# A change to a kernel

A Trainium2 kernel in raw Bass. Each change is traced through the code before it is run; then its result is given, and at the end why.

## The inputs

From the reference program:

~~~python
kernel_name = 'mk_sandwich_d2_jaxref_r8_48b1c0'
~~~

The reference program's inputs, by name, type and shape:

~~~text
L0_attn_x: float32 [2, 1024, 128]
L0_attn_mem: float32 [64, 128]
L0_attn_wq: float32 [128, 128]
L0_attn_wk: float32 [128, 128]
L0_attn_wv: float32 [128, 128]
L0_attn_wo: float32 [128, 128]
L0_attn_w1: float32 [512, 128]
L0_attn_b1: float32 [512]
L0_attn_w2: float32 [128, 512]
L0_attn_b2: float32 [128]
L0_attn_lin1: float32 [128, 128]
L0_attn_lin2: float32 [128, 128]
L0_attn_alpha: float32 []
L0_attn_theta: float32 []
L0_ffn_router_w: float32 [8, 128]
L0_ffn_Wg: float32 [8, 352, 128]
L0_ffn_Wu: float32 [8, 352, 128]
L0_ffn_Wd: float32 [8, 128, 352]
L1_attn_Wd_q_w: float32 [128, 64]
L1_attn_Wd_q_b: float32 [64]
L1_attn_Wu_q_w: float32 [64, 128]
L1_attn_Wu_q_b: float32 [128]
L1_attn_Wq_r_w: float32 [64, 128]
L1_attn_Wq_r_b: float32 [128]
L1_attn_Wk_r_w: float32 [128, 128]
L1_attn_Wk_r_b: float32 [128]
L1_attn_Wd_kv_w: float32 [128, 64]
L1_attn_Wd_kv_b: float32 [64]
L1_attn_Wu_k_w: float32 [64, 128]
L1_attn_Wu_k_b: float32 [128]
L1_attn_Wu_v_w: float32 [64, 128]
L1_attn_Wu_v_b: float32 [128]
L1_attn_Wo_w: float32 [128, 128]
L1_attn_Wo_b: float32 [128]
L1_ffn_W_r: float32 [128, 128]
L1_ffn_W_k: float32 [128, 128]
L1_ffn_W_v: float32 [128, 128]
L1_ffn_mu_r: float32 [128]
L1_ffn_mu_k: float32 [128]
~~~

## The kernel

This version passes the check below. Parts that the changes do not touch are left out, as marked.

~~~python
from contextlib import ExitStack
import numpy as np
import concourse.bass as bass
from concourse import mybir
F32 = mybir.dt.float32
BF16 = mybir.dt.bfloat16
U32 = mybir.dt.uint32
ALU = mybir.AluOpType
ACT = mybir.ActivationFunctionType
AX = mybir.AxisListType
P = 128
B, S, D = 2, 1024, 128
# ... lines 13 to 17 left out
TT = TOK // P
# ... lines 19 to 23 left out
E, TOPK, I = 8, 2, 352
IC = [(0, 128), (128, 128), (256, 96)]
NH1, DH1 = 16, 8
DC = 64
NB = 512
# ... lines 29 to 38 left out
def offsets(pack):
    at, out = 0, {}
# ... lines 41 to 51 left out
def build(nc, packA, packB, packC, x_in, mem, out):
# ... lines 53 to 56 left out
    with ctx:
# ... lines 58 to 69 left out
        ident = w("ident")
        idb = sb("idb", [P, P], BF16)
        X = sb("X", [P, TT, D])
        Y = sb("Y", [P, TT, D])
        epsc = sb("epsc", [P, 1])
        ps = ctx.enter_context(nc.psum_tensor("ps", [P, 8, NB], F32))
# ... lines 76 to 88 left out
def norm_statistics(dve, chain, src, tiles, stats, mv):
    for t in range(tiles):
        last = chain.add(dve.bn_stats(stats[:, t, :], src[:, t, :]))
# ... lines 92 to 95 left out
def residual_norm(nc, sem, ident, ps, X, Y, XNT, epsc, tag, out=None):
    with ExitStack() as c:
# ... lines 98 to 105 left out
        xn_ready, turned, stored = sem(tag + "xn_ready"), sem(tag + "turned"), sem(tag + "stored")
# ... lines 107 to 159 left out
def first_layer(nc, sem, w, ident, idb, ps, X, Y, epsc, WA, WB, packA, packB, x_in, mem,
                loaded_a, loaded_b, loaded_x):
    SCALE = 1.0 / float(np.sqrt(DH0).astype(np.float32))
    with ExitStack() as c0:
# ... lines 164 to 170 left out
        with ExitStack() as c:
# ... lines 172 to 189 left out
            xn_ready, turned, xt_ready = sem("l0_xn_ready"), sem("l0_turned"), sem("l0_xt_ready")
# ... lines 191 to 195 left out
            with nc.Block() as block:
# ... lines 197 to 252 left out
                def _(act):
# ... lines 254 to 262 left out
                    for j in range(5):
# ... lines 264 to 269 left out
                        for h in (0, 1):
                            act.activation(KM[:, h, NB * j:NB * j + n], ps[:, 4 + j % 2, 0:n], ACT.Copy,
                                           scale=w("headmask")[:, h:h + 1]).then_inc(k_out, 1)
# ... lines 273 to 322 left out
            with nc.Block() as block:
                @block.tensor
                def _(pe):
                    pe.wait_ge(cast, 4)
                    for s in range(T0 + 2):
# ... lines 328 to 369 left out
                        if t < T0:
# ... lines 371 to 380 left out
                            for h in range(NH0):
                                hs = slice(DH0 * h, DH0 * (h + 1))
                                ins = pe.matmul(ps[hs, OB, 0:P], V[0:WIN, t + 1, hs], PTB[:, h, :], start=False, stop=True,
                                                tile_position=(0, DH0 * h))
# ... lines 385 to 393 left out
                def _(act):
                    for s in range(T0 + 1):
# ... lines 396 to 410 left out
                        if 0 <= g < T0:
# ... lines 412 to 414 left out
                            act.activation(hT[:, :, :], ps[:, HB, :].rearrange("p (k n) -> p k n", k=HC), ACT.Copy,
                                           scale=0.5).then_inc(q["ht_out"], 1)
# ... lines 417 to 422 left out
                        if 0 <= g < T0:
# ... lines 424 to 426 left out
                            act.activation(errT[:, :], ps[:, EB, P:2 * P], ACT.Copy).then_inc(q["errt_ready"], 1)
                        if t < T0:
# ... lines 429 to 431 left out
                            act.activation(Osb[:, :], ps[:, OB, 0:P], ACT.Copy).then_inc(q["osb_ready"], 1)
                @block.vector
                def _(dve):
                    dve.wait_ge(x_in_ready, 16)
                    for s in range(T0 + 1):
                        t, g = s, s - 1
                        if t < T0:
                            dve.wait_ge(q["s_ready"], t + 1)
# ... lines 440 to 442 left out
                            for k in range(2):
                                dve.tensor_reduce(nmax[:, t % 2, 2 * k:2 * k + 2], ps[:, SB[k], 0:2 * KW].rearrange("p (h k) -> p h k", h=2),
                                                  AX.X, ALU.max, negate=True).then_inc(q["nmax_ready"], 1)
                            dve.wait_ge(q["nmax_ready"], 2 * (t + 1))
                            dve.tensor_scalar(nbias[:, :], nmax[:, t % 2, :], SCALE, None, ALU.mult).then_inc(q["nbias_ready"], 1)
                        if 0 <= g < T0:
# ... lines 449 to 452 left out
                            dve.scalar_tensor_tensor(out=H2[:, :], in0=Th[:, :], scalar=1.0, in1=ps[:, ZB, :],
                                                     op0=ALU.add, op1=ALU.mult).then_inc(q["h_ready"], 1)
                            dve.wait_ge(q["h_ready"], g + 1)
                            dve.scalar_tensor_tensor(out=U[:, :], in0=Th[:, :], scalar=1.0, in1=H2[:, :],
                                                     op0=ALU.subtract, op1=ALU.mult).then_inc(q["u_done"], 1)
                        if t < T0:
                            dve.wait_ge(q["p_ready"], NH0 * (t + 1))
                            dve.reciprocal(rinv[:, :], rowsum[:, :]).then_inc(q["sum_e"], 1)
# ... lines 461 to 463 left out
                            dve.tensor_copy(rwide[:, :, :], rinv[:, :].unsqueeze(2).to_broadcast([P, NH0, DH0])).then_inc(q["rwide_ready"], 1)
                            dve.wait_ge(q["pt_ready"], NH0 * (t + 1))
                            dve.tensor_copy(PTA[:, :, :], ps[:, SB[0], :].rearrange("p (k n) -> p k n", k=NH0)).then_inc(q["pta_out"], 1)
                        if 0 <= g < T0:
# ... lines 468 to 475 left out
                            dve.scalar_tensor_tensor(out=W2[:, :], in0=Th[:, :], scalar=2.0, in1=U[:, :],
                                                     op0=ALU.mult, op1=ALU.subtract).then_inc(q["w_done"], 1)
                        if t < T0:
                            dve.wait_ge(q["osb_ready"], t + 1)
                            dve.tensor_tensor(OT[:, P * t:P * (t + 1)], Osb[:, :], ps[:, OB, P:2 * P], ALU.mult).then_inc(q["ot_ready"], 1)
                        if 0 <= g < T0:
# ... lines 482 to 486 left out
                            dve.scalar_tensor_tensor(out=dz[:, :], in0=W2[:, :], scalar=2.0, in1=ps[:, ZB, :],
                                                     op0=ALU.add, op1=ALU.mult).then_inc(q["dz_ready"], 1)
# ... lines 489 to 497 left out
        updated_mlp(nc, sem, w, ident, ps, XT, OT, dzsum, errsum, G1, G2, Y, loaded_b)
def updated_mlp(nc, sem, w, ident, ps, XT, OT, dzsum, errsum, G1, G2, Y, loaded_b):
    with ExitStack() as c:
# ... lines 501 to 515 left out
        g_psum, tanh_ready, mg_ready, turned, y_ready = (sem("um_g_psum"), sem("um_tanh_ready"), sem("um_mg_ready"),
# ... lines 517 to 520 left out
        with nc.Block() as block:
            @block.vector
            def _(dve):
# ... lines 524 to 534 left out
                dve.scalar_tensor_tensor(out=w1n[:, :], in0=G1, scalar=nth[:, 2:3], in1=w1k[:, :],
                                         op0=ALU.mult, op1=ALU.add).then_inc(new_ready, 1)
                dve.wait_ge(bsum_ready, 1)
                dve.scalar_tensor_tensor(out=b1n[:, :], in0=ps[:, 0, 0:HC], scalar=nth[:, 2:3], in1=b1k[:, :],
                                         op0=ALU.mult, op1=ALU.add).then_inc(new_ready, 1)
                dve.scalar_tensor_tensor(out=b2n[:, :], in0=ps[:, 0, HC:HC + 1], scalar=nth[:, 0:1], in1=b2k[:, :],
                                         op0=ALU.mult, op1=ALU.add).then_inc(new_ready, 1)
                dve.wait_ge(g2t_ready, 1)
                dve.scalar_tensor_tensor(out=w2n[:, :], in0=ps[:, 1, :], scalar=nth[:, 1:2], in1=w2k[:, :],
                                         op0=ALU.mult, op1=ALU.add).then_inc(new_ready, 1)
                for j in range(NJ):
# ... lines 546 to 552 left out
                    dve.scalar_tensor_tensor(out=a1[:, :], in0=t1[:, :], scalar=1.0, in1=swaT[:, :],
                                             op0=ALU.add, op1=ALU.mult).then_inc(a_done, 1)
                    dve.wait_ge(tanh_ready, 2 * j + 2)
                    dve.wait_ge(mem_ready, j + 1)
                    dve.scalar_tensor_tensor(out=a2[:, :], in0=t2[:, :], scalar=1.0, in1=memT[:, :],
                                             op0=ALU.add, op1=ALU.mult).then_inc(a_done, 1)
                    dve.wait_ge(a_done, 2 * j + 2)
                    if j:
                        dve.wait_ge(turned, j)
                    dve.tensor_tensor(mg[:, :], a1[:, :], a2[:, :], ALU.add).then_inc(mg_ready, 1)
            @block.tensor
            def _(pe):
# ... lines 565 to 582 left out
                for j in range(NJ):
                    if j:
                        pe.wait_ge(swa_ready, j)
                    pe.matmul(ps[:, 5, :], w("woT"), OT[:, cols[j]:cols[j] + NB], start=True, stop=True).then_inc(swa_psum, 1)
# ... lines 587 to 601 left out
                    ins.then_inc(turned, 1)
# ... lines 603 to 605 left out
            def _(act):
                act.wait_ge(new_ready, 4)
                for j in range(NJ):
# ... lines 609 to 619 left out
                    act.activation(t1[:, :], ps[:, 6, :], ACT.Tanh, scale=0.5).then_inc(tanh_ready, 1)
                    act.wait_ge(g_psum, 2 * j + 2)
                    act.activation(t2[:, :], ps[:, 7, :], ACT.Tanh, scale=0.5).then_inc(tanh_ready, 1)
                    act.wait_ge(turned, j + 1)
                    act.activation(Y[:, 4 * j:4 * j + 4, :], ps[:, 0, :].rearrange("p (t d) -> p t d", d=D), ACT.Copy,
                                   scale=0.5).then_inc(y_ready, 1)
                act.wait_ge(y_ready, NJ)
def wait(eng, sem, value):
    if isinstance(value, int) and value <= 0:
        return
    eng.wait_ge(sem, value)
def experts(nc, sem, w, ident, ps, XNT, Y, loaded_b, WC, packC, loaded_c):
    with ExitStack() as c:
# ... lines 633 to 639 left out
        with nc.Block() as block:
# ... lines 641 to 650 left out
            def _(act):
                act.wait_ge(d_ready, 1)
                act.activation(ee[:, :, :], dd[:, :, :], ACT.Exp).then_inc(e_ready, 1)
# ... lines 654 to 682 left out
        gu_ready, silu_ready, h_ready, turned, ht_out, down_done, y_out, staged, padded = (
            sem("ex_" + n) for n in "gu_ready silu_ready h_ready turned ht_out down_done y_out staged padded".split())
# ... lines 685 to 688 left out
        with nc.Block() as block:
            @block.tensor
            def _(pe):
# ... lines 692 to 709 left out
                def body(i, first, last):
                    for u in range(U):
# ... lines 712 to 719 left out
                        ins.then_inc(turned, 1)
# ... lines 721 to 727 left out
            def _(act):
# ... lines 729 to 732 left out
                def out_of_psum(i, u):
                    wait(act, turned, U * i + u + 1)
                    wait(act, down_done, U * i + u - 1)
                    act.activation(hT[:, u % 2, :, :], ps[:, TB + u % 2, 0:3 * P].rearrange("p (k n) -> p k n", k=3),
                                   ACT.Copy).then_inc(ht_out, 1)
                def body(i, first):
                    for u in range(U):
                        silu(i, u)
                        if not (first and u == 0):
# ... lines 742 to 747 left out
            def _(dve):
                dve.wait_ge(padded, 1)
                def tile_out(i, k):
                    wait(dve, down_done, U * i + E * (k + 1))
                    dve.tensor_copy(Y[:, bass.ds(2 * i + k, 1), :], ps[:, YB + k % 2, 0:D].unsqueeze(1)).then_inc(y_out, 1)
                def body(i, first):
                    for u in range(U):
                        wait(dve, silu_ready, U * i + u + 1)
                        wait(dve, turned, U * i + u - 1)
                        wait(dve, staged, 2 * (2 * i + u // E + 1))
                        dve.scalar_tensor_tensor(out=h[:, u % 2, 0:I], in0=ps[:, UB + u % 2, 0:I],
                                                 scalar=cs[:, u // E, u % E:u % E + 1], in1=sg[:, u % 2, :],
                                                 op0=ALU.mult, op1=ALU.mult).then_inc(h_ready, 1)
                        if u == 2 and not first:
# ... lines 762 to 770 left out
            def _(pool):
                pool.memset(h[:, :, I:3 * P], 0.0).then_inc(padded, 1)
                def body(i):
                    for k in range(2):
                        wait(pool, gu_ready, E * (2 * i + k - 1))
                        pool.tensor_copy(xs[:, k, :], XNT[:, bass.ds(P * (2 * i + k), P)]).then_inc(staged, 1)
                        wait(pool, h_ready, E * (2 * i + k - 1))
                        pool.tensor_copy(cs[:, k, :].unsqueeze(1), COMB[:, bass.ds(2 * i + k, 1), :]).then_inc(staged, 1)
# ... lines 779 to 781 left out
def second_attention(nc, sem, w, ident, idb, ps, XNT, Y, loaded_c):
    NG = B * NH1 // 4
    KC = S // P
    SCALE = 1.0 / float(np.sqrt(np.float32(NH1 + DC + DC)))
    NR, MR = 9 * DH1, 96
    KR = MR + 3
    NQ = 3
    with ExitStack() as c0:
        def sb(name, shape, dt=F32):
            return c0.enter_context(nc.sbuf_tensor("sa_" + name, shape, dt))
        VA = sb("VA", [P, NG, KC, 4, DH1 + 1])
        ATT = sb("ATT", [P, B, KC, 4, 4 * DH1])
        parts_q = nc.dram_tensor("parts_q", [NG, 3, 4 * DH1, S], BF16, kind="Internal").ap()
        parts_k = nc.dram_tensor("parts_k", [NG, 3, 4 * DH1, S], BF16, kind="Internal").ap()
        QS, KS = sb("QS", [P, NQ, 4, S], BF16), sb("KS", [P, NQ, 4, S], BF16)
        rows_set, parts_out, att_ready = sem("sa_rows_set"), sem("sa_parts_out"), sem("sa_att_ready")
        with ExitStack() as c:
            def sbi(name, shape, dt=F32):
                return c.enter_context(nc.sbuf_tensor("sp_" + name, shape, dt))
            CT = sbi("CT", [P, NB])
            r1, r2, r3, qk = (sbi(n, [P, NB]) for n in ("r1", "r2", "r3", "qk"))
            rest = sbi("rest", [P, NB])
            SPL = sbi("SPL", [P, 2, 3, NB], BF16)
            ct_psum, ct_ready, q_psum, k_psum, v_psum, q_read, k_read, v_read, dve_done, split = (
                sem("sp_" + n) for n in "ct_psum ct_ready q_psum k_psum v_psum q_read k_read v_read dve_done split".split())
            NJ = TOK // NB
            with nc.Block() as block:
                @block.gpsimd
                def _(pool):
                    pool.memset(VA[:, :, :, :, DH1:DH1 + 1], 1.0).then_inc(rows_set, 1)
                    k = 0
                    for n in range(NQ):
                        for dst, a, b, value in ((QS, 64, MR, 0.0), (KS, 64, MR, 0.0), (KS, MR, KR, 1.0)):
# ... lines 815 to 818 left out
                def _(pe):
                    pe.wait_ge(loaded_c, 16)
                    for j in range(NJ):
                        x = XNT[:, NB * j:NB * (j + 1)]
# ... lines 823 to 844 left out
                def _(dve):
# ... lines 846 to 849 left out
                    for j in range(NJ):
                        pos = slice(NB * (j % 2), NB * (j % 2 + 1))
                        cos, sin = w("cos")[:, pos], w("sin")[:, pos]
                        for k, (bank, psum, read, bs) in enumerate((((1, 2, 3), q_psum, q_read, ("b_uq", "b_qr", "b_qr_sw")),
                                                                    ((4, 5, 6), k_psum, k_read, ("b_uk", "b_kr", "b_kr_sw")))):
                            dve.wait_ge(psum, j + 1)
                            chain.add(dve.scalar_tensor_tensor(out=r1[:, :], in0=ps[:, bank[1], :], scalar=w(bs[1]), in1=cos,
                                                               op0=ALU.add, op1=ALU.mult))
                            then(dve.scalar_tensor_tensor(out=r2[:, :], in0=ps[:, bank[2], :], scalar=w(bs[2]), in1=sin,
                                                          op0=ALU.add, op1=ALU.mult))
                            ins = dve.scalar_tensor_tensor(out=r3[:, :], in0=ps[:, bank[0], :], scalar=w(bs[0]), in1=r1[:, :],
                                                           op0=ALU.add, op1=ALU.add)
                            ins.then_inc(read, 1)
                            dve.wait_ge(read, j + 1)
                            then(dve.tensor_tensor(qk[:, :], r3[:, :], r2[:, :], ALU.add))
                            wait(dve, parts_out, 16 * 8 * j)
                            then(dve.tensor_copy(SPL[:, k, 0, :], qk[:, :]))
                            then(dve.tensor_tensor(rest[:, :], qk[:, :], SPL[:, k, 0, :], ALU.subtract))
                            then(dve.tensor_copy(SPL[:, k, 1, :], rest[:, :]))
                            dve.tensor_tensor(SPL[:, k, 2, :], rest[:, :], SPL[:, k, 1, :], ALU.subtract).then_inc(split, 1)
                            dve.wait_ge(split, 2 * j + k + 1)
                        dve.wait_ge(v_psum, j + 1)
                        b, kc = j // 2, 4 * (j % 2)
                        for n in range(4):
                            ins = dve.tensor_tensor(VA[:, 4 * b:4 * b + 4, kc + n, :, 0:DH1],
                                                    ps[:, 7, P * n:P * (n + 1)].rearrange("p (g h d) -> p g h d", h=4, d=DH1),
                                                    w("b_uv_row").rearrange("p (g h d) -> p g h d", h=4, d=DH1), ALU.add)
                            if n < 3:
                                chain.add(ins)
                        ins.then_inc(v_read, 1)
                    dve.wait_ge(v_read, NJ)
                @block.sync
                def _(sp):
                    for j in range(NJ):
                        b, pos = j // 2, slice(NB * (j % 2), NB * (j % 2 + 1))
                        for k, parts in enumerate((parts_q, parts_k)):
                            sp.wait_ge(split, 2 * j + k + 1)
                            for g in range(4):
                                sp.dma_start(parts[4 * b + g, :, :, pos].rearrange("i f n -> f i n"),
                                             SPL[4 * DH1 * g:4 * DH1 * (g + 1), k, :, :]).then_inc(parts_out, 16)
                    sp.wait_ge(parts_out, 16 * 8 * NJ)
        VG = sb("VG", [P, KC, 4, 32])
        PR = sb("PR", [P, 2, 4, S])
        OU = sb("OU", [P, S])
        MX = sb("MX", [P, 4, KC, 2])
        NM, R1, R2 = sb("NM", [P, KC]), sb("R1", [P, KC]), sb("R2", [P, KC])
        MS = sb("MS", [P, 2, KC, KR], BF16)
        RD = sb("RD", [P, KC, 4])
# ... lines 898 to 927 stand in the diff
                sp.wait_ge(rows_set, 1 + 3 * NQ)
                def stack(g):
                    wait(sp, stacked, 16 * NSTACK * g)
                    if not (isinstance(g, int) and g < NQ):
                        sp.wait_ge(st_ready, item_count(g - NQ, IT - 1))
                    for i in range(3):
                        for j in range(3):
                            r = DH1 * (3 * i + j)
                            for dst, parts, k in ((QS, parts_q, i), (KS, parts_k, j)):
                                src = parts[g, k, :, :] if isinstance(g, int) else parts[bass.ds(g, 1), k, :, :].rearrange("o f n -> (o f) n")
                                sp.dma_start(dst[r:r + DH1, bass.ds(g % NQ, 1), :, :].rearrange("d o h n -> d (o h) n"),
                                             src.rearrange("(h d) n -> d h n", d=DH1)).then_inc(stacked, 16)
                for g in range(NQ):
                    stack(g)
                with sp.Fori(NQ, NG) as g:
                    stack(g)
            @block.gpsimd
            def _(pool):
                pool.memset(VG[:, :, :, :], 0.0).then_inc(zeroed, 1)
# ... lines 947 to 953 stand in the diff
                with pool.Fori(1, NG) as g:
                    values(g)
            @block.tensor
            def _(pe):
                pe.wait_ge(zeroed, 2)
                def row_scores(g, x):
# ... lines 960 to 1077 stand in the diff
                    dve.wait_ge(small_done, base + 1)
                    dve.tensor_copy(MS[:, par, :, MR:MR + 1], NM[:, :].unsqueeze(2)).then_inc(small_done, 1)
                    dve.wait_ge(small_done, base + 2)
                    dve.tensor_tensor(R1[:, :].unsqueeze(2), NM[:, :].unsqueeze(2), MS[:, par, :, MR:MR + 1], ALU.subtract).then_inc(small_done, 1)
                    dve.wait_ge(small_done, base + 3)
                    dve.tensor_copy(MS[:, par, :, MR + 1:MR + 2], R1[:, :].unsqueeze(2)).then_inc(small_done, 1)
# ... lines 1084 to 1106 stand in the diff
                body(0, True, False)
# ... lines 1108 to 1115 stand in the diff
            @block.tensor
            def _(pe):
                for j in range(TT // 4):
                    wait(pe, t_out, j - 1)
                    for n in range(4):
                        b, qt = (4 * j + n) // KC, (4 * j + n) % KC
                        ins = pe.transpose(ps[:, j % 2, P * n:P * (n + 1)], ATT[:, b, qt, :, :].rearrange("p g f -> p (g f)"), ident)
                    ins.then_inc(t_ready, 1)
                    pe.wait_ge(t_out, j + 1)
                    wait(pe, y_ready, j - 1)
                    for n in range(4):
                        ins = pe.matmul(ps[:, 2 + j % 2, P * n:P * (n + 1)], attT[:, j % 2, n, :], w("WoL1"), start=True, stop=True)
                    ins.then_inc(o_ready, 1)
            @block.scalar
            def _(act):
                for j in range(TT // 4):
                    act.wait_ge(t_ready, j + 1)
                    wait(act, o_ready, j - 1)
                    act.activation(attT[:, j % 2, :, :], ps[:, j % 2, :].rearrange("p (t d) -> p t d", d=P), ACT.Copy).then_inc(t_out, 1)
            @block.vector
            def _(dve):
                for j in range(TT // 4):
                    dve.wait_ge(o_ready, j + 1)
                    dve.tensor_tensor(Y[:, 4 * j:4 * j + 4, :], ps[:, 2 + j % 2, :].rearrange("p (t d) -> p t d", d=D),
                                      w("b_o_row").unsqueeze(1).to_broadcast([P, 4, D]), ALU.add).then_inc(y_ready, 1)
                dve.wait_ge(y_ready, TT // 4)
def channel_mix(nc, sem, w, ident, ps, XNT, Y):
    NJ = TOK // NB
    with ExitStack() as c:
        def sb(name, shape, dt=F32):
            return c.enter_context(nc.sbuf_tensor("cm_" + name, shape, dt))
        om = sb("om", [P, 2])
        pr, pk = sb("pr", [P, TOK]), sb("pk", [P, TOK])
        xr, xk = sb("xr", [P, TOK]), sb("xk", [P, TOK])
        r, kr, ka, o = sb("r", [P, 2, NB]), sb("kr", [P, 2, NB]), sb("ka", [P, 2, NB]), sb("o", [P, 2, NB])
        one_minus, shifted, zero, mixed = sem("cm_one_minus"), sem("cm_shifted"), sem("cm_zero"), sem("cm_mixed")
        rk_ready, r_out, k_out, ka_ready, v_ready, o_ready, turned, y_ready = (
            sem("cm_" + n) for n in "rk_ready r_out k_out ka_ready v_ready o_ready turned y_ready".split())
        with nc.Block() as block:
            @block.vector
            def _(dve):
                dve.tensor_scalar(om[:, 0:1], w("mu_r"), -1.0, 1.0, ALU.mult, ALU.add).then_inc(one_minus, 1)
                dve.tensor_scalar(om[:, 1:2], w("mu_k"), -1.0, 1.0, ALU.mult, ALU.add).then_inc(one_minus, 1)
                dve.wait_ge(one_minus, 2)
                dve.wait_ge(zero, 4)
                for b in range(B):
                    for n, dst in enumerate((pr, pk)):
                        dve.tensor_scalar(dst[:, S * b + 1:S * (b + 1)], XNT[:, S * b:S * (b + 1) - 1], om[:, n:n + 1], None,
                                          ALU.mult).then_inc(shifted, 1)
                for b in range(B):
                    for h in range(2):
                        a = S * b + NB * h
                        dve.wait_ge(shifted, 2 * (b + 1))
                        for mu, p, x in (("mu_r", pr, xr), ("mu_k", pk, xk)):
                            dve.scalar_tensor_tensor(out=x[:, a:a + NB], in0=XNT[:, a:a + NB], scalar=w(mu), in1=p[:, a:a + NB],
                                                     op0=ALU.mult, op1=ALU.add).then_inc(mixed, 1)
                for j in range(NJ):
                    dve.wait_ge(k_out, j + 1)
                    wait(dve, v_ready, j - 1)
                    dve.tensor_tensor(ka[:, j % 2, :], kr[:, j % 2, :], kr[:, j % 2, :], ALU.mult).then_inc(ka_ready, 1)
                    dve.wait_ge(v_ready, j + 1)
                    dve.wait_ge(r_out, j + 1)
                    wait(dve, turned, j - 1)
                    dve.tensor_tensor(o[:, j % 2, :], r[:, j % 2, :], ps[:, 4 + j % 2, :], ALU.mult).then_inc(o_ready, 1)
            @block.gpsimd
            def _(pool):
                for b in range(B):
                    for dst in (pr, pk):
                        pool.memset(dst[:, S * b:S * b + 1], 0.0).then_inc(zero, 1)
            @block.tensor
            def _(pe):
                def rk(j):
# ... lines 1188 to 1190 left out
                    pe.matmul(ps[:, j % 2, :], w("W_rT"), xr[:, NB * j:NB * (j + 1)], start=True, stop=True)
                    pe.matmul(ps[:, 2 + j % 2, :], w("W_kT"), xk[:, NB * j:NB * (j + 1)], start=True, stop=True).then_inc(rk_ready, 1)
                rk(0)
                for j in range(NJ):
# ... lines 1195 to 1201 left out
                    for n in range(4):
                        ins = pe.transpose(ps[:, 6 + j % 2, P * n:P * (n + 1)], o[:, j % 2, P * n:P * (n + 1)], ident)
                    ins.then_inc(turned, 1)
            @block.scalar
            def _(act):
                for j in range(NJ):
# ... lines 1208 to 1212 left out
                    act.wait_ge(turned, j + 1)
                    act.activation(Y[:, 4 * j:4 * j + 4, :], ps[:, 6 + j % 2, :].rearrange("p (t d) -> p t d", d=D),
                                   ACT.Copy).then_inc(y_ready, 1)
                act.wait_ge(y_ready, NJ)
def _packed(pack, parts):
    cols = []
    for name, n in pack:
# ... lines 1220 to 1222 left out
        cols.append(full)
    return np.ascontiguousarray(np.concatenate(cols, axis=1))
def _layout(x):
# ... lines 1226 to 1233 left out
    g = {k: np.asarray(v) for k, v in x.items()}
# ... lines 1235 to 1238 left out
    a = {
        "masks": masks, "ones3": ones3,
        "woT": g["L0_attn_wo"].T, "wqT": g["L0_attn_wq"].T, "wkT": g["L0_attn_wk"].T, "wvT": g["L0_attn_wv"].T,
        "ident": np.eye(P, dtype=np.float32),
# ... lines 1243 to 1257 left out
    angle = (np.arange(S, dtype=np.float32)[:, None] * theta[None, :]).astype(np.float64)
# ... lines 1259 to 1261 left out
    q = {k[8:]: v for k, v in g.items() if k.startswith("L1_attn_")}
# ... lines 1263 to 1281 left out
def kernel(**inputs):
    import concourse.bacc as bacc
    from concourse.bass_utils import run_bass_kernel_spmd
    pack_a, pack_b, pack_c = _layout({k: v for k, v in inputs.items() if k not in ("L0_attn_x", "L0_attn_mem")})
# ... lines 1286 to 1294 left out
~~~

## The check

Each version is built for the chip and then run in the instruction-level simulator with its race detector on. The run must end, and the outputs must be finite and agree with the reference within bounds. A version can fail by a data race, a semaphore race, a deadlock, NaN or inf, wrong values, a read of memory that it has not written, or a refusal by the build. The simulator fills memory that was never written with NaN and refuses most reads of bytes that still belong to an earlier tile.

## Change 1, to the kernel above

~~~diff
--- before.py
+++ after.py
@@ -898,30 +898,40 @@
         (st_ready, st_used, pv_done, s_ready, smax_done, ms_ready, stacked, vg_ready, ou_ready, turned, small_done,
          rd_ready, zeroed) = (sem("sm_" + n) for n in
                               "st_ready st_used pv_done s_ready smax_done ms_ready stacked vg_ready ou_ready turned small_done rd_ready zeroed".split())
-        IT = 4 * KC + 4
-        ST, PV = 2, 6
+        SLOTS = 4 * KC
+        IT = SLOTS + 4
+        ST, PV = 4, 6
         NSTACK = 18
+        NQR = S // 4
         def items(last):
             out = []
-            for kc in range(KC):
-                for h in range(4):
-                    out.append(("scores", kc, h))
-                    if kc == 0 and h == 1:
-                        out.append(("maxima", 0, 3))
-                    if kc in (2, 4, 6) and h == 2 and not last:
-                        out.append(("maxima", 1, kc // 2 - 1))
+            for s in range(SLOTS):
+                out.append(("scores", s // 4, s % 4))
+                if s == 2:
+                    out.append(("maxima", 0, 3))
+                if s in (10, 18, 26) and not last:
+                    out.append(("maxima", 1, s // 8 - 1))
             return out
-        def item_count(g, k):
-            return IT * g + 3 + k + 1
-        def bank_of(k):
-            return ST + 2 * ((k + 1) % 2)
+        def item_count(g, k, half=1):
+            return 2 * (IT * g + 3 + k) + half + 1
+        def slot_count(g, s, half=1, last=False):
+            return item_count(g, items(last).index(("scores", s // 4, s % 4)), half)
         def maxima_item(g, h):
             if h == 3:
-                return item_count(g, 2)
+                return item_count(g, 3)
             if isinstance(g, int) and g == 0:
-                return h + 1
-            k = [n for n, it in enumerate(items(False)) if it == ("maxima", 1, h)][0]
-            return item_count(g - 1, k)
+                return 2 * (h + 1)
+            return item_count(g - 1, items(False).index(("maxima", 1, h)))
+        def sums_in_slot(s):
+            if s == 0:
+                return [(1, KC - 2, 3)]
+            if s in (1, 2, 3, 4):
+                return [(1, KC - 1, s - 1)]
+            if s in (6, 7, 8):
+                return [(0, 0, s - 6)]
+            if s == 9:
+                return [(0, 0, 3), (0, 1, 0)]
+            return [(0, (s - 5) // 4, (s - 5) % 4)] if s > 9 else []
         with nc.Block() as block:
             @block.sync
             def _(sp):
@@ -947,7 +957,7 @@
                 pool.memset(MS[:, :, :, :], 0.0).then_inc(zeroed, 1)
                 pool.wait_ge(zeroed, 2)
                 def values(g):
-                    wait(pool, pv_done, KC * g)
+                    wait(pool, pv_done, SLOTS * g)
                     pool.tensor_copy(VG[:, :, :, 0:DH1 + 1],
                                      VA[:, bass.ds(g, 1), :, :, :].rearrange("p o k h d -> p (o k) h d")).then_inc(vg_ready, 1)
                 values(0)
@@ -960,118 +970,120 @@
                     h, qt, par = x // KC, x % KC, g % NQ
                     if x == 0:
                         wait(pe, stacked, 16 * NSTACK * (g + 1))
+                    wait(pe, smax_done, SLOTS * g + x - 1)
                     for n in range(2):
-                        wait(pe, smax_done, 8 * KC * g + 2 * x + n - 1)
-                        pe.matmul(ps[:, n, :], QS[0:MR, bass.ds(par, 1), h, P * qt:P * (qt + 1)].rearrange("p o n -> p (o n)"),
-                                  KS[0:MR, bass.ds(par, 1), h, NB * n:NB * (n + 1)].rearrange("p o n -> p (o n)"),
-                                  start=True, stop=True).then_inc(s_ready, 1)
-                def maxima_rows(g, h, at, bank):
+                        ins = pe.matmul(ps[:, 2 * (x % 2) + n, :], QS[0:MR, bass.ds(par, 1), h, P * qt:P * (qt + 1)].rearrange("p o n -> p (o n)"),
+                                        KS[0:MR, bass.ds(par, 1), h, NB * n:NB * (n + 1)].rearrange("p o n -> p (o n)"),
+                                        start=True, stop=True)
+                    ins.then_inc(s_ready, 1)
+                def maxima_rows(g, h, at):
                     wait(pe, ms_ready, 4 * g + h + 1)
-                    wait(pe, st_used, at - 2)
-                    for qt in range(KC):
-                        ins = pe.matmul(ps[0:KR, bank + qt // 4, P * (qt % 4):P * (qt % 4 + 1)], MS[:, h % 2, qt, :], idb[:, :],
-                                        start=True, stop=True)
-                    ins.then_inc(st_ready, 1)
-                def key_scores(g, kc, h, at, bank):
+                    for n in range(2):
+                        wait(pe, st_used, at + n - 2)
+                        for qt in range(4 * n, 4 * n + 4):
+                            ins = pe.matmul(ps[0:KR, ST + n, P * (qt % 4):P * (qt % 4 + 1)], MS[:, h % 2, qt, :], idb[:, :],
+                                            start=True, stop=True)
+                        ins.then_inc(st_ready, 1)
+                def key_scores(g, kc, h, at):
                     par = g % NQ
                     if kc == 0:
                         wait(pe, st_used, maxima_item(g, h))
-                    wait(pe, st_used, at - 2)
                     for n in range(2):
-                        ins = pe.matmul(ps[:, bank + n, :], KS[0:KR, bass.ds(par, 1), h, P * kc:P * (kc + 1)].rearrange("p o n -> p (o n)"),
-                                        QS[0:KR, bass.ds(par, 1), h, NB * n:NB * (n + 1)].rearrange("p o n -> p (o n)"),
-                                        start=True, stop=True)
-                    ins.then_inc(st_ready, 1)
-                def values(g, kc, n, last=False):
-                    if n == 0:
-                        k = max(m for m, it in enumerate(items(last)) if it[0] == "scores" and it[1] == kc)
-                        wait(pe, st_used, item_count(g, k))
-                        if kc == 0:
-                            wait(pe, vg_ready, g + 1)
-                            wait(pe, rd_ready, 2 * g)
+                        wait(pe, st_used, at + n - 2)
+                        pe.matmul(ps[:, ST + n, :], KS[0:KR, bass.ds(par, 1), h, P * kc:P * (kc + 1)].rearrange("p o n -> p (o n)"),
+                                  QS[0:KR, bass.ds(par, 1), h, NB * n:NB * (n + 1)].rearrange("p o n -> p (o n)"),
+                                  start=True, stop=True).then_inc(st_ready, 1)
+                def values(g, kc, q, last=False):
+                    if q == 0:
+                        wait(pe, st_used, slot_count(g, 4 * kc + 3, 1, last))
+                    if kc == 0:
+                        wait(pe, vg_ready, g + 1)
+                        wait(pe, rd_ready, 4 * (g - 1) + (4 if q > 1 else 2))
                     for h in range(4):
-                        ins = pe.matmul(ps[32 * h:32 * (h + 1), PV + n, :], VG[:, kc, h, :], PR[:, kc % 2, h, NB * n:NB * (n + 1)],
-                                        start=(kc == 0), stop=(kc == KC - 1), tile_position=(0, 32 * h))
-                    if n == 1:
-                        ins.then_inc(pv_done, 1)
-                def turn(g):
-                    wait(pe, ou_ready, g + 1)
-                    for qt in range(KC):
-                        ins = pe.transpose(ps[:, PV + qt // 4, P * (qt % 4):P * (qt % 4 + 1)], OU[:, P * qt:P * (qt + 1)], ident)
+                        ins = pe.matmul(ps[32 * h:32 * (h + 1), PV + q // 2, NQR * (q % 2):NQR * (q % 2 + 1)], VG[:, kc, h, :],
+                                        PR[:, kc % 2, h, NQR * q:NQR * (q + 1)], start=(kc == 0 and q % 2 == 0),
+                                        stop=(kc == KC - 1), tile_position=(0, 32 * h), skip_group_check=True)
+                    ins.then_inc(pv_done, 1)
+                def turn(g, n):
+                    wait(pe, ou_ready, 2 * g + n + 1)
+                    for qt in range(4):
+                        ins = pe.transpose(ps[:, PV + n, P * qt:P * (qt + 1)], OU[:, NB * n + P * qt:NB * n + P * (qt + 1)], ident)
                     ins.then_inc(turned, 1)
                 def body(g, first, last):
+                    s = 0
                     for k, (kind, kc, h) in enumerate(items(last)):
-                        at, bank = item_count(g, k), bank_of(k)
+                        at = item_count(g, k, 0)
                         if kind == "maxima":
-                            maxima_rows(g + kc, h, at, bank)
+                            maxima_rows(g + kc, h, at)
                             continue
-                        key_scores(g, kc, h, at, bank)
+                        if s in (4, 6) and not first:
+                            turn(g - 1, s // 2 - 2)
+                        for back, chunk, q in sums_in_slot(s):
+                            if not (first and back):
+                                values(g - back, chunk, q, last and not back)
+                        key_scores(g, kc, h, at)
                         if not last:
-                            row_scores(g + 1, 4 * kc + h)
-                        if h in (1, 3):
-                            n = h // 2
-                            if kc == 0 and not first:
-                                values(g - 1, KC - 1, n)
-                            if kc > 1:
-                                values(g, kc - 1, n, last)
-                        if (kc, h) == (1, 1) and not first:
-                            turn(g - 1)
-                        if (kc, h) in ((1, 3), (2, 0)):
-                            values(g, 0, kc - 1, last)
+                            row_scores(g + 1, s)
+                        s += 1
                 for h in range(4):
                     for qt in range(KC):
                         row_scores(0, KC * h + qt)
                     if h:
-                        maxima_rows(0, h - 1, h, ST + 2 * ((h - 1) % 2))
+                        maxima_rows(0, h - 1, 2 * h - 1)
                 body(0, True, False)
                 with pe.Fori(1, NG - 1) as g:
                     body(g, False, False)
                 body(NG - 1, False, True)
+                values(NG - 1, KC - 2, 3, True)
+                for q in range(4):
+                    values(NG - 1, KC - 1, q, True)
                 for n in range(2):
-                    values(NG - 1, KC - 1, n, True)
-                turn(NG - 1)
+                    turn(NG - 1, n)
             @block.scalar
             def _(act):
-                def rows_out(g, h, at, bank):
-                    act.wait_ge(st_ready, at)
-                    act.activation(QS[MR:KR, bass.ds(g % NQ, 1), h, :],
-                                   ps[MR:KR, bank:bank + 2, :].rearrange("p a n -> p (a n)").unsqueeze(1), ACT.Copy).then_inc(st_used, 1)
-                def sums_out(g):
-                    wait(act, pv_done, KC * (g + 1))
-                    wait(act, turned, g)
-                    act.activation(OU[:, :], ps[:, PV:PV + 2, :].rearrange("p a n -> p (a n)"), ACT.Copy).then_inc(ou_ready, 1)
+                def rows_out(g, h, at):
+                    for n in range(2):
+                        act.wait_ge(st_ready, at + n)
+                        act.activation(QS[MR:KR, bass.ds(g % NQ, 1), h, NB * n:NB * (n + 1)], ps[MR:KR, ST + n, :].unsqueeze(1),
+                                       ACT.Copy).then_inc(st_used, 1)
+                def sums_out(g, n):
+                    wait(act, pv_done, SLOTS * g + 4 * (KC - 1) + 2 * (n + 1))
+                    act.activation(OU[:, NB * n:NB * (n + 1)], ps[:, PV + n, :], ACT.Copy).then_inc(ou_ready, 1)
                 def body(g, first, last):
+                    s = 0
                     for k, (kind, kc, h) in enumerate(items(last)):
-                        at, bank = item_count(g, k), bank_of(k)
+                        at = item_count(g, k, 0)
                         if kind == "maxima":
-                            rows_out(g + kc, h, at, bank)
+                            rows_out(g + kc, h, at)
                             continue
-                        act.wait_ge(st_ready, at)
-                        wait(act, pv_done, KC * g + kc - 1)
-                        act.activation(PR[:, kc % 2, h, :], ps[:, bank:bank + 2, :].rearrange("p a n -> p (a n)"), ACT.Exp,
-                                       scale=SCALE).then_inc(st_used, 1)
-                        if kc == 0 and h == 3 and not first:
-                            sums_out(g - 1)
+                        for n in range(2):
+                            act.wait_ge(st_ready, at + n)
+                            wait(act, pv_done, SLOTS * g + 4 * (kc - 2) + 2 * (n + 1))
+                            act.activation(PR[:, kc % 2, h, NB * n:NB * (n + 1)], ps[:, ST + n, :], ACT.Exp,
+                                           scale=SCALE).then_inc(st_used, 1)
+                        if s in (3, 5) and not first:
+                            sums_out(g - 1, (s - 3) // 2)
+                        s += 1
                 for h in range(3):
-                    rows_out(0, h, h + 1, ST + 2 * (h % 2))
+                    rows_out(0, h, 2 * h + 1)
                 body(0, True, False)
                 with act.Fori(1, NG - 1) as g:
                     body(g, False, False)
                 body(NG - 1, False, True)
-                sums_out(NG - 1)
+                for n in range(2):
+                    sums_out(NG - 1, n)
             @block.vector
             def _(dve):
                 dve.wait_ge(zeroed, 2)
                 def row_maxima(g, x):
                     h, qt = x // KC, x % KC
-                    for n in range(2):
-                        wait(dve, s_ready, 8 * KC * g + 2 * x + n + 1)
-                        if qt == 0:
-                            wait(dve, small_done, 4 * (4 * g + h) - 12)
-                        dve.tensor_reduce(MX[:, h, qt, n:n + 1], ps[:, n, :], AX.X, ALU.max).then_inc(smax_done, 1)
+                    wait(dve, s_ready, SLOTS * g + x + 1)
+                    if qt == 0:
+                        wait(dve, small_done, 4 * (4 * g + h) - 12)
+                    dve.tensor_reduce(MX[:, h, qt, :], ps[:, 2 * (x % 2):2 * (x % 2) + 2, :], AX.X, ALU.max).then_inc(smax_done, 1)
                 def split_maxima(g, h):
                     par, base = h % 2, 4 * (4 * g + h)
-                    wait(dve, smax_done, 8 * KC * g + 2 * KC * (h + 1))
+                    wait(dve, smax_done, SLOTS * g + KC * (h + 1))
                     if not (isinstance(g, int) and g == 0 and h < 2):
                         wait(dve, st_ready, maxima_item(g, h - 2) if h >= 2 else maxima_item(g - 1, h + 2))
                     dve.tensor_reduce(NM[:, :], MX[:, h, :, :], AX.X, ALU.max, negate=True).then_inc(small_done, 1)
@@ -1084,23 +1096,23 @@
                     dve.wait_ge(small_done, base + 4)
                     dve.tensor_tensor(MS[:, par, :, MR + 2:MR + 3], R1[:, :].unsqueeze(2), MS[:, par, :, MR + 1:MR + 2],
                                       ALU.subtract).then_inc(ms_ready, 1)
-                def divide(g):
-                    wait(dve, turned, g + 1)
-                    sums = ps[:, PV:PV + 2, :].rearrange("p a (q h d) -> p (a q) h d", h=4, d=32)
-                    dve.reciprocal(RD[:, :, :].unsqueeze(3), sums[:, :, :, DH1:DH1 + 1]).then_inc(rd_ready, 1)
-                    dve.wait_ge(rd_ready, 2 * g + 1)
-                    dve.tensor_tensor(ATT[:, bass.ds(g // 4, 1), :, bass.ds(g % 4, 1), :].rearrange("p o q r (h d) -> p (o q r) h d", h=4),
-                                      sums[:, :, :, 0:DH1], RD[:, :, :].unsqueeze(3).to_broadcast([P, KC, 4, DH1]),
-                                      ALU.mult).then_inc(rd_ready, 1)
+                def divide(g, n):
+                    wait(dve, turned, 2 * g + n + 1)
+                    sums = ps[:, PV + n, :].rearrange("p (q h d) -> p q h d", h=4, d=32)
+                    rd = RD[:, 4 * n:4 * n + 4, :].unsqueeze(3)
+                    dve.reciprocal(rd, sums[:, :, :, DH1:DH1 + 1]).then_inc(rd_ready, 1)
+                    dve.wait_ge(rd_ready, 4 * g + 2 * n + 1)
+                    dve.tensor_tensor(ATT[:, bass.ds(g // 4, 1), 4 * n:4 * n + 4, bass.ds(g % 4, 1), :].rearrange("p o q r (h d) -> p (o q r) h d", h=4),
+                                      sums[:, :, :, 0:DH1], rd.to_broadcast([P, 4, 4, DH1]), ALU.mult).then_inc(rd_ready, 1)
                 def body(g, first, last):
-                    for x in range(4 * KC):
+                    for x in range(SLOTS):
                         if not last:
                             row_maxima(g + 1, x)
                             if x % KC == KC - 1:
                                 split_maxima(g + 1, x // KC)
-                        if x == 6 and not first:
-                            divide(g - 1)
-                for x in range(4 * KC):
+                        if x in (4, 6) and not first:
+                            divide(g - 1, x // 2 - 2)
+                for x in range(SLOTS):
                     row_maxima(0, x)
                     if x % KC == KC - 1:
                         split_maxima(0, x // KC)
@@ -1108,8 +1120,9 @@
                 with dve.Fori(1, NG - 1) as g:
                     body(g, False, False)
                 body(NG - 1, False, True)
-                divide(NG - 1)
-                dve.wait_ge(rd_ready, 2 * NG)
+                for n in range(2):
+                    divide(NG - 1, n)
+                dve.wait_ge(rd_ready, 4 * NG)
         attT = sb("attT", [P, 2, 4, P])
         t_ready, t_out, o_ready, y_ready = sem("so_t_ready"), sem("so_t_out"), sem("so_o_ready"), sem("so_y_ready")
         with nc.Block() as block:
~~~

### Trace

1. Hunks in order.
 - Constants: SLOTS=32, IT=36, ST=4, PV=6, NQR=256. `bank_of` is dropped, and `item_count` now counts half items. `slot_count` and `sums_in_slot` are new.
 - Pool: `values` waits `pv_done` at SLOTS*g.
 - PE: `row_scores` uses banks 2*(x%2)+n (0..3) with one `s_ready` per x. `maxima_rows` and `key_scores` use banks 4 and 5 by half. `values` works by quarter q in banks 6 and 7. `turn` works by half.
 - ACT: `rows_out`, Exp and `sums_out` work by half.
 - DVE: one reduce over two banks per x, and `divide` by half.
 - Tail: `rd_ready` 4*NG.

2. Item numbering. `items(False)` holds 32 scores, maxima(0,3) after s=2, and maxima(1,0..2) after s=10, 18, 26, so 36=IT. `items(last)` holds 33. In order: index 0,1,2 are s0..2, 3 is maxima(0,3), 4 is s3. `maxima_item(g,3)` = item_count(g,3), which is right. `s // 8 - 1` gives 0,1,2 for 10,18,26. The prologue has three maxima items of two halves, so st_used is 6 before the body. item_count(0,0,0)=2*3+0+1=7 is the first half of s0. The prologue uses at=2*h-1 with h-1 as index: 1,3,5, and ACT uses 2*h+1: 1,3,5. These agree. For g=0, `maxima_item(0,h)`=2(h+1) is the second half of item h.

3. Banks 4/5 on PE against ACT. Half n of an item has number at+n and waits `st_used` >= at+n-2, the previous use of the same bank. Parity is constant: at is always odd, so half 0 is odd. Each st_ready is one increment per half. ACT waits at+n, then reads bank ST+n. While ACT reads bank 4, PE writes bank 5, which is another bank. This closes.

4. row_scores. For x, PE waits `smax_done` >= 32g+x-1, meaning reduce x-2 (count x-1) is done, the same bank pair. `s_ready` increments on the second matmul only; the Trainium skill's tensor engine page says matmuls start and complete in program order, so both are done. DVE waits 32g+x+1. The reduce reads ps[:, two banks, 512] and AX.X reduces the innermost dimension into [P,2], matching `MX[:, h, qt, :]`. One PSUM input spanning two banks is not excluded. For x=0 at g>0: smax_done >= 32g-1, the reduce of x=30 in the previous group, the same banks 0/1. Good. The wait with g a loop value is an expression and never negative here (g+1>=2).

5. DVE reuse of MX. `row_maxima` at qt=0 waits `small_done` >= 4*(4g+h)-12, that is, splits through index 4g+h-4 complete. Splits add four `small_done`: reduce, copy, tensor, copy; index i-4 finished means 4(i-3)=4i-12. Fine. split waits `smax_done` 32g+8(h+1), right. MS reuse waits `st_ready` at `maxima_item(.., h-2)`, the second half, so both halves of the matmuls reading MS[par] are complete. Right.

6. Is that split wait reachable? split(g+1,0) occurs after x=7 in body g and waits maxima_item(g,2): for g>0 it is in body g-1 at s=26. split(g+1,1) after x=15 waits maxima_item(g,3), item 3 of body g. split(g+1,2), after x=23, waits maxima(g+1,0), after s=10 in body g; PE there needs `ms_ready` 4(g+1)+1, from split 0 after x=7. PE has issued row_scores x=0..10 by then. But row_scores(g+1, 10) needs smax_done through x=8, which comes after split 0, which is satisfied. split(…,3) after x=31 waits maxima(g+1,1) after s=18, needing split 1 after x=15. Maxima(g+1,2) after s=26 needs split 2 after x=23. Maxima(0 kind,3) at body g+1 needs split 3, after x=31. None forms a cycle.
 In the prologue, maxima_rows(0,h-1) follows row_scores of head h. split(0,2) waits maxima_item(0,0)=2, issued after head-1 rows; PE's head-2 rows need DVE reduces only. DVE's split(0,3) waits count 4, PE's maxima(0,1) after head-2 rows. Fine. maxima_rows at=3 waits st_used>=1, from ACT rows_out. Fine.

7. QS row writes. rows_out(g+1,h) writes QS[96:99, (g+1)%3, h]. Its earlier readers are key_scores of group g-2, in an older body. Because st_ready for these items follows PE order, those readers completed before. `stack` refills rows 0..71 of slot g%3 after `st_ready` >= item_count(g-3, IT-1). With half default 1 this is 2*(36(g-3)+38)+2, the last half of body g-3 (g-3<=4, so no last body with 33 items, as NG=8). row_scores(g-3) ran earlier in PE order. Right. The 96-partition quadrant start is unchanged: `ps[MR:KR, ST + n, :].unsqueeze(1)` gives [3,1,512], matching QS[…,1,512].

8. key_scores at kc==0 waits `st_used` maxima_item(g,h), at s=0..3. For s=3, maxima(0,3) precedes at index 3. It waits the second half of item 3, number at of s3 minus 1. ACT does rows_out without depending on s3. Fine. Heads 0..2 of g>0: in the previous body.

9. Sums schedule. s=0: group g-1 chunk 6 q3. s=1..4: g-1 chunk 7 q0..3. s=6,7,8: chunk 0 q0..2; s=9: chunk 0 q3, chunk 1 q0; s=10: (10-5)//4=1, q=1; s=11: chunk 1 q2; s=12: q3; s=13: chunk 2 q0; s=31: (26)//4=6, q=2. Then q3 in the next s=0. Sequence continuous: per group 32 increments, order 4*chunk+q. The end of the last group adds chunk 6 q3 and chunk 7. Count 32. Good.
 Data readiness: q==0 waits `slot_count(g,4kc+3)`. chunk 1 q0 at s=9: needs slot 7's Exp, issued earlier. chunk 2 q0 at s=13 needs slot 11. chunk 6 q0 at s=29 needs slot 27. g-1 chunk 7 q0 at s=1: slot 31 of g-1, with last=False → item index 35. Fine. For the last body with last=True: `last and not back` selects the list properly.

10. PR reuse. Exp(kc,h,n) writes PR[kc%2] and waits `pv_done` >= 32g+4(kc-2)+2(n+1): for n=0, q0 and q1 of chunk kc-2 done (they read columns 0..511); n=1, all four. For kc=0, g>0: 32(g-1)+24+2(n+1): chunk 6 of g-1. At s=0, n=1 needs chunk 6 q3, issued by PE at s=0 before key_scores. Fine. kc=1, s=4: n=0 needs chunk 7 q0,q1 (s=1,2); n=1 needs q3 at s=4, issued before key_scores s=4. kc=2, s=8: n=0 needs chunk 0 q0,q1 (s=6,7), n=1 needs q3, count 4. Chunk 0 q3 is issued at s=9, after key_scores s=8.

11. Question: does that stall? ACT at s=8 n=1 blocks until PE issues chunk 0 q3 at s=9. PE at s=9 first does values(0,q3), values(1,q0), then key_scores s=9. Before that, row_scores(g+1,8) depends on DVE only. values(g,1,q0) waits slot 7 Exp, done. So PE gets there: key_scores s=8's n=1 waits at-1, slot 7's second half. No cycle. kc=3, s=12: n=0 needs chunk 1 q1 (s=10), n=1 q3 at s=12, before key_scores. kc=7, s=28: chunk 5 q3 at s=28. Good.
 The maxima item after s=10 sits between and of `st_used` needs item s10 only.

12. PV banks 6/7 across groups. `sums_out(g-1,0)` on ACT after slot 3 waits pv_done 32(g-1)+28+2, chunk 7 q1, issued s=2. `sums_out(g-1,1)` after slot 5 waits chunk 7 q3, issued s=4. turn(g-1,0) at s=4 is issued before values chunk 7 q3 and waits ou_ready 2(g-1)+1, after ACT's Exp s=3. Exp s=3 needs pv_done chunk 6 q3 and key_scores s3, both issued. Fine. turn writes bank 6; q3 writes bank 7. turn(g-1,1) at s=6 waits ou_ready 2g, after Exp s=5, which with n=1 needs chunk 7 q3. Issued s=4. Good.
 While ACT reads bank 6 for sums_out(0), PE may write bank 7 (q2,q3). ACT reading bank 7 waits all four. Bank 6 next PE write is turn, after ou_ready. No collision.
 DVE divide(n) reads bank 6+n after turned. Next PE write of bank 6: chunk 0 q0 at s=6, which waits `rd_ready` 4(g-1)+2, divide half 0 done; q>1 waits +4. Divide at DVE x=4 and x=6. PE at s=6 waits rd_ready half 0: DVE after row_maxima x=4 needs s_ready x=4, issued. q2 at s=8 waits divide 1 after x=6. Good. Divide(…,1) waits turn at s=6. DVE waits until PE reaches s=6; row_scores for x=5 needs x=3. Fine; DVE x=5,6 rows need PE s=5, s=6: s=6 turn and values precede row_scores(6), and divide 0 already happened at x=4. No cycle.
 In the last body DVE skips rows and runs divides directly. Good.

13. Waits for kc==0 with g-back: q values are for g itself, never back. At g=0 the target 4(-1)+… is <=0: -2 and 0, skipped by `wait`. OK.

14. OU reuse: sums_out(g,n) overwrites the OU half read by turn(g-1,n); the `turned` wait was removed. ACT waits pv_done 32g+30, chunk 7 of group g, issued after turn(g-1,0) on PE in program order. Matmuls and transposes complete in order, and the pv_done increment rides a later matmul, so the reads are finished. The race detector would order this through the PE stream. For n=1 likewise.

15. has_written and start flags. q0 with kc==0 uses start=True in bank 6 on each 32h quadrant; q1 uses start=False into columns 256..511 whose bits were cleared by q0's start. Per the Trainium skill's PSUM page, `first_mm` clears the whole bank on the quadrant, so q1 finds clear bits and overwrites. At kc=0, q0 precedes q1 in PE order; the same for q2,q3. The preceding transposes set bits but the clear covers them. Four column tiles h are separate quadrants. `skip_group_check=True` suits the interleaved group. stop flags have no effect on data. Whether the builder accepts that keyword is not shown; the Trainium skill does not say, and the page on the language lists no signature.

 The passing code's tile row (0) with K=128: the four matmuls are column tiles, allowed in one bank on disjoint partitions.

16. VG reuse. Pool `values(g)` waits pv_done 32g, all matmuls of g-1. PE chunk 0 of g at s=6 waits vg_ready g+1. chunk 7 q3 of g-1 at s=4. No cycle.

17. divide shapes. sums: 512 columns → "(q h d)" 4,4,32. rd = RD[:,4n:4n+4,:] [P,4,4,1]; the input [P,4,4,1] matches. ATT[:, 1, 4, 1, 32] rearranged "p o q r (h d) -> p (o q r) h d" gives [P,4,4,8]. `rd.to_broadcast([P,4,4,DH1])` matches. ATT's o q r merges: sizes 1,4,1, as the earlier form with 8. rd wait 4g+2n+1: half n begins at 4g+2n, the reciprocal gives +1. RD rewrite by the next group is on DVE after the tensor_tensor of the previous group; no explicit wait is needed within a group, because halves differ. The RD half n of group g+1 follows ATT multiply of g: its completion reaches DVE through rd_ready → PE values → pv_done → ACT → turn → turned. Ordered.
 For rd_ready: could the wait 4g+1 be met by another increment? The prior 4g increments: the tensor_tensor of divide(g-1,1) gives 4g and is ordered by that same chain. For divide(g,1): wait 4g+3 when divide(g,0)'s multiply may still be in flight. The reciprocal of half 1 and the multiply of half 0 come from one engine, which completes in order; PE at s=6 waits rd_ready 4(g-1)+2.

18. That intermediate: divide(g-1,1)'s reciprocal issues after `turned` 2(g-1)+2, from turn 1 at s=6, issued before values chunk 0 q0. So half 0's multiply may be unfinished when the next reciprocal starts; increments are same-engine FIFO, so order holds. PE's wait 4(g-1)+2 is met by two in-order increments. Other semaphores (`smax_done`, `mixed`) count this way too.

19. The DVE reduce on x reads banks 0..3 and PE writes the other pair; bank 2/3 were ST earlier and now serve rows only. Earlier uses of banks before this block are separated by the Block's end. In the tail block banks 0..3 are reused after the block too.

20. Loop semaphore expressions: `wait(pe, rd_ready, 4 * (g - 1) + ...)` and `32*g+...` are affine in g. `slot_count(g - back, ...)` uses item_count with g-1. Maximum counts: st_ready about 2*288=576; `smax_done` 256; within earlier scale (8*KC*NG=512, st 291). stacked reaches 16*18*8=2304, so 576 is small.

21. Weighing. No wait lacks its increments, each bank's reuse is covered, and no cycle appears. The riskiest access is q1's `start=False` write in bank 6, closed by the bank-wide clear of q0 in PE order and `rd_ready`. The residual risk is the builder's keyword and the detector's view of OU. The forecast is a pass.

Verdict before the run: it passes the check (chance of passing: 80 in 100).

### Result

The version passed the check.

## Why change 1 passed

A near version failed with a data race:

~~~text
RaceCondition: Single-core race (core 0)
WRITE(sa_VG) without proper synchronization with prior op READ(sa_VG) which is PE instruction #2031, but this WRITE is only synchronized with PE instructions through #2026.
Prior Instruction I-5118 :  PE Matmult wait:S[sm_st_used]>=34 out=[dt.float32@ps_set+3072:[[4096, 32], [1, 256]]] in=[dt.float32@sa_PR_set:[[8192, 128], [1, 256]], dt.float32@sa_VG_set+256:[[1024, 128], [1, 32]]] start_tensor_calc=False stop_tensor_calc=False tile_size=(128, 32) tile_position=(0, 0) 
[cut]
~~~

From that version to this one:

~~~diff
--- before.py
+++ after.py
@@ -924,4 +924,6 @@
             return item_count(g - 1, items(False).index(("maxima", 1, h)))
         def sums_in_slot(s):
+            if s == 0:
+                return [(1, KC - 2, 3)]
             if s in (1, 2, 3, 4):
                 return [(1, KC - 1, s - 1)]
@@ -956,5 +958,5 @@
                 pool.wait_ge(zeroed, 2)
                 def values(g):
-                    wait(pool, pv_done, KC * g)
+                    wait(pool, pv_done, SLOTS * g)
                     pool.tensor_copy(VG[:, :, :, 0:DH1 + 1],
                                      VA[:, bass.ds(g, 1), :, :, :].rearrange("p o k h d -> p (o k) h d")).then_inc(vg_ready, 1)
@@ -1033,4 +1035,5 @@
                     body(g, False, False)
                 body(NG - 1, False, True)
+                values(NG - 1, KC - 2, 3, True)
                 for q in range(4):
                     values(NG - 1, KC - 1, q, True)
@@ -1046,5 +1049,4 @@
                 def sums_out(g, n):
                     wait(act, pv_done, SLOTS * g + 4 * (KC - 1) + 2 * (n + 1))
-                    wait(act, turned, 2 * (g - 1) + n + 1)
                     act.activation(OU[:, NB * n:NB * (n + 1)], ps[:, PV + n, :], ACT.Copy).then_inc(ou_ready, 1)
                 def body(g, first, last):
~~~

VG has one buffer, and Pool overwrites it for group g while PE may still be reading it for group g-1. That reuse could most easily have broken, because `pv_done` changes unit: the kernel before the change incremented it once per chunk (at `n == 1`), so `KC * g` covered a group. Now each quarter increments it, 32 per group. `wait(pool, pv_done, SLOTS * g)` keeps the full group covered.

The near version kept `KC * g`, so for g=1 Pool wrote after 8 quarters, the end of chunk 1. The message names a PE read of `sa_VG_set+256`, which is chunk 2 (128 elements per chunk), writing `ps_set+3072` (bank 6, first quarter), with `sm_st_used>=34`, which equals `slot_count(0, 11)`. That is chunk 2 q0, head 0, the first VG read the wait of 8 leaves uncovered. PE #2026 fits the last matmul of chunk 1 q3, with four score matmuls between.

The 32 also needs every quarter issued: the `s == 0` entry supplies chunk 6 q3, without which a looped group gives 31. What the near version's missing quarter would do is not run.

The deciding rule, from the code and the message: a semaphore target must cover every read before the overwrite.

On a chip. No chip run of this version is shown, and a pass in the simulator leaves that open.

The trace in hindsight. Step 16 decided it: "Pool `values(g)` waits pv_done 32g, all matmuls of g-1", resting on step 9's count of 32 increments. The closing step instead ranked q1's `start=False` write as riskiest, though the near version broke at the VG reuse.

Step 20 is false in a side remark: "st 291". In the earlier code the last item is `IT * g + 3 + k + 1` = 36*7+3+32+1 = 288. Nothing rests on it.

Step 15 left open whether the builder accepts `skip_group_check=True`; the pass settles that it does. The pass also settles, for the simulator's detector, the doubt over OU after the `turned` wait was gone.

To carry over. When a change makes a semaphore count finer units, recompute every wait on it, on every engine, especially the one guarding a single-buffer overwrite, and check that every unit is actually issued.
